# A change to a kernel

A Trainium2 kernel in raw Bass. Each change is traced through the code before it is run; then its result is given, and at the end why.

## The inputs

The reference program's inputs, by name, type and shape:

~~~text
x: float32 [2, 48, 48, 384]
L0_conv_in_proj_w: float32 [768, 384]
L0_conv_conv_w: float32 [768, 1, 3, 3]
L0_conv_conv_b: float32 [768]
L0_conv_x_proj_weight: float32 [4, 44, 192]
L0_conv_dt_projs_weight: float32 [4, 192, 12]
L0_conv_dt_projs_bias: float32 [4, 192]
L0_conv_A_logs: float32 [768, 16]
L0_conv_Ds: float32 [768]
L0_conv_out_norm_w: float32 [768]
L0_conv_out_norm_b: float32 [768]
L0_conv_out_proj_w: float32 [384, 768]
L1_conv_W_qkv: float32 [384, 1152]
L1_conv_gp_w: float32 [20, 384]
L1_conv_t_param: float32 [1]
L1_conv_W_proj: float32 [384, 384]
L3_conv_qkv_w: float32 [384, 1152]
L3_conv_qkv_b: float32 [1152]
L3_conv_proj_w: float32 [384, 384]
L3_conv_proj_b: float32 [384]
L3_conv_rel_pos_h: float32 [63, 64]
L3_conv_rel_pos_w: float32 [63, 64]
~~~

## The kernel

This version passes the check below. Parts that the changes do not touch are left out, as marked.

~~~python
import concourse.bass as bass
from concourse import mybir
from contextlib import ExitStack
F32 = mybir.dt.float32
BF16 = mybir.dt.bfloat16
ALU = mybir.AluOpType
ACT = mybir.ActivationFunctionType
AX = mybir.AxisListType
B, H, W, C = 2, 48, 48, 384
L = H * W
T = B * L
CT = C // 128
GN_GROUP = C // 32
CI = 2 * C
K = 4
D_IN = CI // K
NS = 16
R = 12
KINDS = 3
# ... lines 20 to 23 left out
BY, BX = 8, 16
NBX = W // BX
# ... lines 26 to 35 left out
    def sb(self, name, shape, dt=F32):
        return self.stack.enter_context(self.nc.sbuf_tensor(f"{self.name}_{name}", shape, dt))
    def psum(self, name, shape, dt=F32):
        return self.stack.enter_context(self.nc.psum_tensor(f"{self.name}_{name}", shape, dt))
    def sem(self, name):
        s = self.nc.alloc_semaphore(f"{self.name}_{name}")
        self.sems.append(s)
        return s
# ... lines 44 to 50 left out
def spans(total, width):
    return [(s, min(width, total - s)) for s in range(0, total, width)]
# ... lines 53 to 55 left out
        idn = ph.sb("idn", [128, 128])
        xcm = ph.sb("xcm", [128, CT, T])
        ps = [ph.psum(f"ps{r}", [128, CT, 128]) for r in range(2)]
        s_idn, s_turned, s_copied, s_stored = (ph.sem(n) for n in ("idn", "turned", "copied", "stored"))
# ... lines 60 to 64 left out
            def _(sp):
                sp.dma_start(idn[:, :], ident).then_inc(s_idn, 16)
                for r in range(2):
                    sp.dma_start(tok[:, r, :], x_v[r]).then_inc(s_tok[r], 16)
                with sp.Fori(1, T // 256) as i:
                    for r in range(2):
                        sp.wait_ge(s_turned, 2 * i + r - 1)
                        sp.dma_start(tok[:, r, :], x_v[2 * i + r]).then_inc(s_tok[r], 16)
                sp.wait_ge(s_copied, T // 128)
                sp.dma_start(xc.rearrange("(t p) n -> p t n", p=128), xcm[:, :, :]).then_inc(s_stored, 16)
                sp.wait_ge(s_stored, 16)
# ... lines 76 to 91 left out
            def _(dve):
                with dve.Fori(0, T // 256) as i:
                    for r in range(2):
                        dve.wait_ge(s_turned, 2 * i + r + 1)
                        dve.tensor_copy(xcm_v[:, :, 2 * i + r, :], ps[r][:, :, :]).then_inc(s_copied, 1)
# ... lines 97 to 100 left out
        idn = ph.sb("idn", [128, 128])
        ps = [ph.psum(f"ps{r}", [128, CT, 128]) for r in range(2)]
        s_idn, s_turned, s_copied = (ph.sem(n) for n in ("idn", "turned", "copied"))
        s_chn = [ph.sem(f"chn{r}") for r in range(2)]
        s_out = [ph.sem(f"out{r}") for r in range(2)]
        xc_v = xc.rearrange("(t p) (n w) -> n p t w", p=128, w=128)
        out_v = out.rearrange("(n p) c -> n p c", p=128)
        with nc.Block() as block:
            @block.sync
            def _(sp):
                sp.dma_start(idn[:, :], ident).then_inc(s_idn, 16)
                for r in range(2):
                    sp.dma_start(chn[:, r, :, :], xc_v[r]).then_inc(s_chn[r], 16)
                with sp.Fori(1, T // 256) as i:
                    for r in range(2):
                        sp.wait_ge(s_turned, 2 * i + r - 1)
                        sp.dma_start(chn[:, r, :, :], xc_v[2 * i + r]).then_inc(s_chn[r], 16)
# ... lines 118 to 145 left out
            def _(act):
                with act.Fori(0, T // 256) as i:
                    for r in range(2):
                        act.wait_ge(s_copied, 2 * i + r + 1)
                        act.dma_start(out_v[2 * i + r], tok[:, r, :]).then_inc(s_out[r], 16)
                for r in range(2):
                    act.wait_ge(s_out[r], 16 * (T // 256))
def rows_first(ap):
    return ap.rearrange("p (b y x) -> p y b x", b=NBX, y=BY)
def group_norm(nc, tag, xc, xn, gmat, blocks=False, eps=1e-5):
    NCH = 6
# ... lines 157 to 160 left out
        gm = ph.sb("gm", [128, CT, C])
        stats = ph.sb("stats", [128, CT, B, NCH, 6])
        mv = ph.sb("mv", [128, CT, B, 2])
        mean = ph.sb("mean", [128, CT, B])
        dev = ph.sb("dev", [128, CT, B])
        spread = ph.sb("spread", [128, CT, B])
        std = ph.sb("std", [128, CT, B])
        rstd = ph.sb("rstd", [128, CT, B])
        epsc = ph.sb("epsc", [128, 1])
        ps = ph.psum("ps", [128, 2, CT, B])
        s_gm, s_mv, s_mean, s_spread, s_var, s_std, s_xn, s_out, s_link = (
            ph.sem(n) for n in ("gm", "mv", "mean", "spread", "var", "std", "xn", "out", "link"))
        s_x = [ph.sem(f"x{t}") for t in range(CT)]
        xc_v = xc.rearrange("(t p) (b n) -> t p b n", p=128, b=B)
        xn_v = xn.rearrange("(t p) (b n) -> t p b n", p=128, b=B)
        with nc.Block() as block:
            @block.sync
            def _(sp):
                for t in range(CT):
                    sp.dma_start(x[:, t, :, :], xc_v[t]).then_inc(s_x[t], 16)
                sp.dma_start(gm[:, :, :], gmat.rearrange("(t p) c -> p t c", p=128)).then_inc(s_gm, 16)
                for t in range(CT):
                    sp.wait_ge(s_xn, B * NPIECE * (t + 1))
                    sp.dma_start(xn_v[t], xo[:, t, :, :]).then_inc(s_out, 16)
                sp.wait_ge(s_out, 16 * CT)
# ... lines 186 to 188 left out
                def link(ins):
                    chain[0] += 1
                    ins.then_inc(s_link, 1)
                    dve.wait_ge(s_link, chain[0])
# ... lines 193 to 234 left out
            def _(act):
                act.wait_ge(s_var, 1)
                act.activation(std[:, :, :], ps[:, 1, :, :], ACT.Sqrt, bias=epsc[:, :]).then_inc(s_std, 1)
PH, PW = H + 2, W + 2
CH = 8 * W
NC0 = L // CH
TAPS, CONV_B, SKIP, DT_B, A_LOG = 0, 9, 10, 11, 12
# ... lines 242 to 254 left out
        idn = ph.sb("idn", [128, 128])
        diag = ph.sb("diag", [128, 2, PE_TAPS, 128])
        pad = ph.sb("pad", [128, 2, PH, PW])
        ut = ph.sb("ut", [128, 2, L])
        sums = ph.sb("sums", [128, 2, CH])
        pi = [ph.psum(f"pi{r}", [128, CH]) for r in range(2)]
        pc = [ph.psum(f"pc{r}", [128, CH]) for r in range(2)]
        s_w, s_zero, s_projected, s_placed, s_diag, s_conv, s_taps, s_silu, s_out0, s_out1 = (
            ph.sem(n) for n in "w zero in pad diag conv taps u out0 out1".split())
        s_out = [s_out0, s_out1]
        s_x = [ph.sem(f"x{t}") for t in range(CT)]
        units = [(k, kind) for k in range(K) for kind in range(KINDS)]
# ... lines 267 to 385 left out
def scan_inputs(nc, u, w_x, w_dt, params, dt_out, du_out, b_out, c_out):
    HB = B * NS
# ... lines 388 to 393 left out
    units = [(k, t) for k in range(K) for t in range(KINDS)]
# ... lines 395 to 410 left out
        ps = ph.psum("ps", [128, 8, WC])
# ... lines 412 to 449 left out
            def _(pool):
                pool.memset(turn[:, :], -0.75 * 3 ** -0.5).then_inc(s_turn, 1)
# ... lines 452 to 558 left out
def selective_scan(nc, u, dt_in, du_in, b_in, c_in, params, sel, ident, y):
    HB = B * NS
    TH = 3
    HL = L // TH
# ... lines 563 to 567 left out
    with Phase(nc, "ss") as ph:
# ... lines 569 to 572 left out
        idn = ph.sb("idn", [128, 128])
# ... lines 574 to 579 left out
        ps = ph.psum("ps", [128, 8, 512])
# ... lines 581 to 583 left out
        s_pb, s_out = ([ph.sem(f"{n}{r}") for r in range(2)] for n in ("pb", "out"))
# ... lines 585 to 592 left out
        with nc.Block() as block:
# ... lines 594 to 598 left out
                def rows(k):
                    sp.dma_start(pb[:, k % 2, :], b_in[k]).then_inc(s_pb[k % 2], 16)
# ... lines 601 to 704 left out
            def _(act):
# ... lines 706 to 710 left out
                def decays(g, i, r):
                    k, t, h = thirds[g]
                    act.wait_ge(s_state, NS * g + RING * i + (r + RING - 1))
                    act.activation(decay[r % 2], dt[:, (KINDS * k + t) % 2, HL * h:HL * (h + 1)], ACT.Exp,
                                   scale=of_state(a_rate[:, k, t // 2, :], i, r)).then_inc(s_decay, 1)
# ... lines 716 to 774 left out
def norm_project(nc, y, norm_w, norm_b, w_out, xc, out, eps=1e-5):
    NT = CI // 128
    with Phase(nc, "np") as ph:
# ... lines 778 to 783 left out
        epsc = ph.sb("epsc", [128, 1])
        sq = ph.sb("sq", [128, NT, CH])
        yc = ph.sb("yc", [128, 3, NT, CH])
        std = ph.sb("std", [128, CH])
        rstd = ph.sb("rstd", [128, CH])
# ... lines 789 to 792 left out
        (s_w, s_ones, s_turned, s_mean, s_centred, s_squared, s_var, s_std, s_rstd, s_scaled, s_affine, s_projected, s_sum, s_out) = (
            ph.sem(n) for n in "w ones turned mean yc sq var std rstd scaled yn o sum out".split())
        s_y_loaded = [ph.sem(f"y{r}") for r in range(2)]
        s_x = [ph.sem(f"x{b}") for b in range(B)]
        N = B * NC0
        xc_v, out_v = (z.rearrange("(t p) (b n) -> b p t n", p=128, b=B) for z in (xc, out))
# ... lines 799 to 802 left out
        with nc.Block() as block:
# ... lines 804 to 821 left out
            def _(pool):
                pool.memset(ones[:, :], 1.0 / CI).then_inc(s_ones, 1)
                pool.memset(epsc[:, :], eps).then_inc(s_ones, 1)
                for m in range(N):
                    pool.wait_ge(s_rstd, m + 1)
                    for j in range(NT):
                        pool.tensor_tensor(yc[:, m % 3, j, :], yc[:, m % 3, j, :], rstd[:, :],
                                           ALU.mult).then_inc(s_scaled, 1)
            @block.vector
            def _(dve):
# ... lines 832 to 854 left out
                def invert(m):
                    dve.wait_ge(s_std, m + 1)
                    if m:
                        dve.wait_ge(s_scaled, NT * m)
                    dve.reciprocal(rstd[:, :], std[:, :]).then_inc(s_rstd, 1)
                def finish(m):
                    b, c = m // NC0, m % NC0
                    dve.wait_ge(s_x[b], 16)
                    for o in range(CT):
                        old = x[:, b, o, c * CH:(c + 1) * CH]
                        dve.wait_ge(s_projected, CT * m + o + 1)
                        dve.tensor_tensor(old, po[(CT * m + o) % 2][:, :], old, ALU.add).then_inc(s_sum, 1)
# ... lines 867 to 879 left out
            def _(act):
                act.wait_ge(s_w, 48)
                act.wait_ge(s_ones, 2)
                def squares(m):
                    if m:
                        act.wait_ge(s_var, m)
                    for j in range(NT):
                        act.wait_ge(s_centred, NT * m + j + 1)
                        act.activation(sq[:, j, :], yc[:, m % 3, j, :], ACT.Square).then_inc(s_squared, 1)
                def affine(m):
                    for j in range(NT):
                        act.wait_ge(s_scaled, NT * m + j + 1)
                        act.activation(yc[:, m % 3, j, :], yc[:, m % 3, j, :], ACT.Identity, scale=nw[:, j:j + 1],
                                       bias=nb[:, j:j + 1]).then_inc(s_affine, 1)
                squares(0)
                for m in range(N):
                    act.wait_ge(s_var, m + 1)
                    if m:
                        act.wait_ge(s_rstd, m)
                    act.activation(std[:, :], pv[:, :], ACT.Sqrt, bias=epsc[:, :]).then_inc(s_std, 1)
# ... lines 900 to 905 left out
            def _(pe):
# ... lines 907 to 918 left out
                def mean(m):
# ... lines 920 to 926 left out
                    last.then_inc(s_mean, 1)
                def variance(m):
                    pe.wait_ge(s_squared, NT * (m + 1))
                    if m:
                        pe.wait_ge(s_std, m)
                    for j in range(NT):
                        last = pe.matmul(pv[:, :], ones[:, :], sq[:, j, :], start=j == 0, stop=j == NT - 1)
                    last.then_inc(s_var, 1)
                mean(0)
                for m in range(N):
                    if (m + 1) % NC0:
                        mean(m + 1)
                    variance(m)
                    if m:
                        outputs(m - 1)
                    if m + 1 < N and (m + 1) % NC0 == 0:
                        mean(m + 1)
                outputs(N - 1)
# ... lines 945 to 1060 stand in the diff
                def link(ins):
# ... lines 1062 to 1102 stand in the diff
    if peel:
        for r in range(2):
            body(r, 0, r)
    with eng.Fori(1 if peel else 0, n // 2) as i:
        for r in range(2):
            body(2 * i + r, i, r)
def project_split(nc, tag, xn, w, scale, bias, parts, plain):
    with Phase(nc, f"ps{tag}") as ph:
        x = ph.sb("x", [128, CT, T])
        wt = ph.sb("wt", [128, 2, CT, 128])
        sc = ph.sb("sc", [128, 2 * CT])
        bi = ph.sb("bi", [128, 2 * CT])
# ... lines 1115 to 1117 left out
        ps = [ph.psum(f"ps{r}", [128, SWP]) for r in range(2)]
        s_aff, s_mm, s_y, s_p0, s_rest, s_p1, s_p2 = (
            ph.sem(n) for n in "affine matmul y part0 rest part1 part2".split())
        s_x = [ph.sem(f"x{t}") for t in range(CT)]
# ... lines 1122 to 1128 left out
        with nc.Block() as block:
            @block.sync
            def _(sp):
                sp.dma_start(sc[:, :], scale).then_inc(s_aff, 16)
                sp.dma_start(bi[:, :], bias).then_inc(s_aff, 16)
                for r in range(2):
                    sp.dma_start(wt[:, r, :, :], w_v[r]).then_inc(s_w[r], 16)
                for t in range(CT):
                    sp.dma_start(x[:, t, :], xn.rearrange("(t p) n -> t p n", p=128)[t]).then_inc(s_x[t], 16)
# ... lines 1138 to 1152 left out
            def _(pe):
                for t in range(CT):
                    pe.wait_ge(s_x[t], 16)
# ... lines 1156 to 1165 left out
            def _(dve):
                dve.sem_inc(s_y, 2)
                dve.wait_ge(s_aff, 32)
                def plain_chunk(j, i, r, c):
# ... lines 1170 to 1173 left out
                    dve.tensor_scalar(y[:, r, b, k * SWP:(k + 1) * SWP], ps[c % 2][:, :], cols(bi[:, :], 1)[:, j, :],
                                      cols(sc[:, :], 1)[:, j, :], ALU.add, ALU.mult).then_inc(s_y, 1)
                def rest_chunk(j, r, c):
# ... lines 1177 to 1180 left out
                    dve.tensor_tensor(rest[:, c % 2, :], y[:, r, b, k * SWP:(k + 1) * SWP],
                                      p[0][:, r, b, k * SWP:(k + 1) * SWP], ALU.subtract).then_inc(s_rest, 1)
# ... lines 1183 to 1190 left out
            def _(act):
                def body(j, i, r):
                    for c in range(NB):
                        b, k = c // NCP, c % NCP
                        part = slice(k * SWP, (k + 1) * SWP)
                        act.wait_ge(s_y, NB * j + (c + 3))
                        act.activation(p[0][:, r, b, part], y[:, r, b, part], ACT.Copy).then_inc(s_p0, 1)
                        act.wait_ge(s_rest, NB * j + (c + 1))
                        act.activation(p[1][:, r, b, part], rest[:, c % 2, :], ACT.Copy).then_inc(s_p1, 1)
                pairs(act, JOBS, body)
            @block.gpsimd
            def _(pool):
                def body(j, i, r):
                    for c in range(NB):
                        b, k = c // NCP, c % NCP
                        part = slice(k * SWP, (k + 1) * SWP)
                        pool.wait_ge(s_p1, NB * j + (c + 1))
                        pool.tensor_tensor(p[2][:, r, b, part], rest[:, c % 2, :], p[1][:, r, b, part],
                                           ALU.subtract).then_inc(s_p2, 1)
                pairs(pool, JOBS, body)
# ... lines 1211 to 1219 left out
def values(nc, tag, xn, w, bias, v, nh, dh):
    with Phase(nc, f"va{tag}") as ph:
# ... lines 1222 to 1226 left out
        ps = [ph.psum(f"ps{r}", [128, C]) for r in range(2)]
        s_w, s_xs, s_mm, s_vs = (ph.sem(n) for n in "w xs matmul vs".split())
        s_x = [ph.sem(f"x{b}") for b in range(B)]
        s_out = [ph.sem(f"out{r}") for r in range(2)]
# ... lines 1231 to 1249 left out
            def _(pool):
                def body(b, i, r):
                    pool.wait_ge(s_x[b], 16)
                    pool.wait_ge(s_mm, QT * b + 2 * i + (r + 1))
                    pool.tensor_copy(xs[:, r, :, :], x_t[:, :, b, 2 * i + r, :]).then_inc(s_xs, 1)
                tiles(pool, body)
# ... lines 1256 to 1268 left out
            def _(dve):
                dve.sem_inc(s_vs, 2)
                dve.wait_ge(s_w, 32)
                def body(b, i, r):
                    dve.wait_ge(s_mm, QT * b + 2 * i + (r + 3))
                    if b or not isinstance(i, int):
                        dve.wait_ge(s_out[r], 16 * (QT // 2 * b + i))
                    dve.tensor_tensor(vs[:, r, :], ps[r][:, :], bi[:, :], ALU.add).then_inc(s_vs, 1)
                tiles(dve, body, peel=True)
def project_out(nc, tag, att, w, bias, xc, out, sums=None, inverse=None):
    with Phase(nc, f"po{tag}") as ph:
# ... lines 1280 to 1283 left out
        ps = [ph.psum(f"ps{r}", [128, SWP]) for r in range(2)]
        s_w, s_mm, s_sum, s_out = (ph.sem(n) for n in "w matmul sum out".split())
        s_a = [ph.sem(f"a{b}") for b in range(B)]
        s_x = [ph.sem(f"x{b}") for b in range(B)]
        NB = CT * NCP
        if sums is not None:
            nhb = sums.shape[0]
            rows = B * C // nhb
# ... lines 1292 to 1297 left out
        xc_v, out_v = (z.rearrange("(t p) (b n) -> b p t n", p=128, b=B) for z in (xc, out))
        with nc.Block() as block:
# ... lines 1300 to 1345 left out
            def _(dve):
# ... lines 1347 to 1357 left out
                def body(b, i, m):
# ... lines 1359 to 1364 left out
                    if sums is not None:
                        old = xo.rearrange("p (y b x) -> p y b x", b=NBX, y=BY)
# ... lines 1367 to 1375 left out
    N = B * QT
    with Phase(nc, "gw") as ph:
        gp = ph.sb("gp", [128, CT, TG])
        idn = ph.sb("idn", [128, 128])
# ... lines 1380 to 1382 left out
        top = ph.sb("top", [128, 2, NH1])
# ... lines 1384 to 1390 left out
        ps = [ph.psum(f"ps{r}", [128, NH1, GP]) for r in range(2)]
# ... lines 1392 to 1396 left out
        s_out = ph.sem("out")
        q_v = q.rearrange("(b c p) (t w) -> b t p c w", b=B, p=128, w=128)
        out_v = parts.rearrange("a (b f p) n -> a f p b n", b=B, f=2)
# ... lines 1400 to 1450 left out
                def link(ins):
                    chain[0] += 1
                    ins.then_inc(s_tlink, 1)
                    dve.wait_ge(s_tlink, chain[0])
# ... lines 1455 to 1500 left out
            def _(pool):
                pool.sem_inc(s_p2, 1)
                def body(n, i, r):
                    pool.wait_ge(s_p1, n + 1)
                    pool.tensor_tensor(at(2, n), rest[:, :, :], at(1, n), ALU.subtract).then_inc(s_p2, 1)
                pairs(pool, N, body)
def relative(nc, q, relw, rel_w, rel_h):
    HEADS = 128 // D3
    N = B * NH3 // HEADS
# ... lines 1510 to 1514 left out
        ps = [ph.psum(f"ps{r}", [HEADS * H, 8, H]) for r in range(2)]
        s_rel, s_mm, s_p0, s_rest, s_p1, s_p2 = (ph.sem(n) for n in "rel matmul part0 rest part1 part2".split())
        s_q = [ph.sem(f"q{r}") for r in range(2)]
        s_out = [ph.sem(f"out{r}") for r in range(2)]
# ... lines 1519 to 1579 left out
            def _(act):
                for h in range(N):
                    r = h % 2
                    if h >= 2:
                        act.wait_ge(s_out[r], 16 * STORES * (h // 2))
                    for m in range(NC):
                        act.wait_ge(s_mm, NC * h + m + 1)
                        act.activation(at(r, 0, m), of(ps[m % 2][:, :, :], m), ACT.Copy).then_inc(s_p0, 1)
            @block.vector
            def _(dve):
                def split(n):
                    h, m = n // NC, n % NC
                    dve.wait_ge(s_p0, n + 1)
                    if n >= 2:
                        dve.wait_ge(s_p2, n - 1)
                    dve.tensor_tensor(of(rest[:, m % 2, :, :], m), of(ps[m % 2][:, :, :], m),
                                      at(h % 2, 0, m), ALU.subtract).then_inc(s_rest, 1)
# ... lines 1597 to 1606 left out
            def _(pool):
                for h in range(N):
                    for m in range(NC):
                        pool.wait_ge(s_p1, NC * h + m + 1)
                        pool.tensor_tensor(at(h % 2, 2, m), of(rest[:, m % 2, :, :], m), at(h % 2, 1, m),
                                           ALU.subtract).then_inc(s_p2, 1)
# ... lines 1613 to 1627 left out
def gated_attention(nc, nhb, dh, loads, score_sets, gate, v_dram, att_out, bias_dram, identb):
# ... lines 1629 to 1633 left out
    G = 128 // dh
# ... lines 1635 to 1657 left out
        bias = ph.sb("bias", [128, QT])
# ... lines 1659 to 1663 left out
        zero = ph.sb("zero", [128, 2])
# ... lines 1665 to 1667 left out
        ps = ph.psum("ps", [128, 8, 512])
# ... lines 1669 to 1683 left out
        def steps(eng, run, sums=nothing, logs=nothing, turn=nothing, flush=nothing, begin=nothing,
                  attend=nothing, end=nothing):
# ... lines 1686 to 1754 left out
            def _(pool):
                for r in range(3):
                    pool.memset(ops[score_sets[0][1]][bias_rows:bias_rows + 3, r, :], 1.0).then_inc(s_const, 1)
# ... lines 1758 to 1845 left out
                def sums(one):
                    act.wait_ge(s_diff, one.n + 1)
                    act.activation(ediff[:, :, :], diff[:, :, :], ACT.Exp).then_inc(s_ediff, 1)
# ... lines 1849 to 1866 left out
                def link(h, n, ins):
                    ins.then_inc(s_link, 1)
                    dve.wait_ge(s_link, N_LINK * h.n + n)
# ... lines 1870 to 1908 left out
                def sums(one):
                    dve.wait_ge(s_exped, CHUNKS * (one.n + 1) + NA)
                    dve.wait_ge(s_max_taken, CHUNKS * (one.n + 1))
                    link(one, 1, dve.tensor_reduce(nm[:, :], nmax[:, :, :], AX.X, ALU.min))
                    dve.tensor_tensor(diff[:, :, :], nm[:, :].unsqueeze(2).to_broadcast([128, QT, NC]),
                                      nmax[:, :, :], ALU.subtract).then_inc(s_diff, 1)
                    dve.wait_ge(s_ediff, one.n + 1)
                    link(one, 2, dve.tensor_tensor(ze[:, :, :], zsum[:, :, :], ediff[:, :, :], ALU.mult))
                    dve.tensor_reduce(z[:, :], ze[:, :, :], AX.X, ALU.add).then_inc(s_sum, 1)
# ... lines 1918 to 1933 left out
def relative_attention(nc, nhb, dh, q, k, plain_q, plain_k, rel_w, rel_h, v_dram, att_out, sum_out, bias_dram, ind, ind_a, identb):
    SW = 384
    QC = 768
    NQ = L // QC
# ... lines 1938 to 1945 left out
    G = 128 // dh
# ... lines 1947 to 1953 left out
    HROWS = HALF * BY
    A_BANK, B_BANK, O_BANK = 0, 2, 6
    units = [(h, c) for h in range(nhb) for c in range(NQ)]
    with Phase(nc, "at3") as ph:
# ... lines 1958 to 1977 left out
        ps = ph.psum("ps", [128, 8, 512])
# ... lines 1979 to 1989 left out
        with nc.Block() as block:
# ... lines 1991 to 2091 left out
            def _(pool):
                pool.memset(ones[:, :], 1.0).then_inc(s_zero, 1)
            @block.tensor
            def _(pe):
# ... lines 2096 to 2133 left out
                def keys(u, m):
                    h, c = units[u]
                    r, rk, b = u % 2, h % 2, QT * u + m
                    for sub in range(NSUB):
                        rows = slice(sub * dh, (sub + 1) * dh)
# ... lines 2139 to 2155 left out
                def sums(u, nxt):
                    pe.wait_ge(s_acc, (QT - 1) * (u + 1))
                    pe.wait_ge(s_max_taken, CHUNKS * min(nxt + 1, NU))
                    if u:
                        pe.wait_ge(s_zsb, u)
                    for g in range(GZ):
                        last = pe.matmul(ps[32 * g:32 * g + 32, A_BANK + 1, 0:ZW], ones[:, :],
                                         acc[:, u % 2, g * ZW:(g + 1) * ZW], start=True, stop=True, skip_group_check=True)
                    last.then_inc(s_zprod, 1)
                for u in range(-1, NU):
                    for m in range(QT):
                        before, after = steps(m)[:2], steps(m)[2:]
# ... lines 2168 to 2219 left out
            def _(dve):
                dve.memset(bparts[:, :], 0.0).then_inc(s_zero, 1)
                dve.wait_ge(s_zero, 2)
                N_LINK = 4
                def largest(u, a):
                    dve.wait_ge(s_scored, CHUNKS * u + a + 1)
                    if a == 0 and u:
                        dve.wait_ge(s_link, N_LINK * (u - 1) + 1)
                    dve.tensor_reduce(nmax[:, a // NKC, a % NKC:a % NKC + 1], bank(A_BANK + a % 2), AX.X, ALU.max,
                                      negate=True).then_inc(s_max_taken, 1)
                def bias(u):
                    def link(n, ins):
                        ins.then_inc(s_link, 1)
                        dve.wait_ge(s_link, N_LINK * u + n)
# ... lines 2234 to 2240 left out
                    dve.tensor_tensor(bparts[:, 2 * TQ:3 * TQ], rest[:, :], bparts[:, 1 * TQ:2 * TQ],
                                      ALU.subtract).then_inc(s_bias_parts, 1)
# ... lines 2243 to 2247 left out
                def add(u, m):
                    b = QT * u + m
                    dve.wait_ge(s_exped, b + 1)
                    if m == 1:
                        if u >= 2:
                            dve.wait_ge(s_zprod, u - 1)
                        dve.tensor_tensor(acc[:, u % 2, :], w[:, (b - 1) % WB, :], w[:, b % WB, :], ALU.add).then_inc(s_acc, 1)
                    else:
                        dve.wait_ge(s_acc, (QT - 1) * u + m - 1)
                        dve.tensor_tensor(acc[:, u % 2, :], acc[:, u % 2, :], w[:, b % WB, :], ALU.add).then_inc(s_acc, 1)
# ... lines 2258 to 2270 left out
def network(nc, a, out):
# ... lines 2272 to 2275 left out
    x0, x1, x2, x3, x4, xn = (dram(n, [C, T]) for n in "x0 x1 x2 x3 x4 xn".split())
    split = dram("split", [3, 2 * B * C, L], BF16)
    q, k = split[:, 0:B * C, :], split[:, B * C:, :]
    plain = dram("plain", [2 * B * C, L])
    attended = dram("attended", [B * C, L])
    to_channels(nc, a["x"], x0, a["ident"])
    u, y = dram("u", [K * KINDS, 128, L]), dram("y", [K * KINDS, 128, L])
    group_norm(nc, "0", x0, xn, a["group_mean"])
    dt, du = dram("dt", [K * KINDS, 128, L]), dram("du", [K * KINDS, 128, L])
    b_rows, c_rows = dram("b_rows", [K, 3 * B * NS, L], BF16), dram("c_rows", [K * B * NS, L])
    conv_inputs(nc, xn, a["w_in"], a["params0"], a["ident"], u)
    scan_inputs(nc, u, a["w_x"], a["w_dt"], a["params0"], dt, du, b_rows, c_rows)
    selective_scan(nc, u, dt, du, b_rows, c_rows, a["params0"], a["one_hot"], a["ident"], y)
    norm_project(nc, y, a["norm_w"], a["norm_b"], a["w_out"], x0, x1)
    v1 = dram("v1", [B * NH1, 128, QT, D1])
    g = dram("g", [3, B * NH1 * GP, L], BF16)
    turned1 = dram("turned1", [3 * QT, 128], BF16)
    group_norm(nc, "1", x1, xn, a["group_mean"])
    project_split(nc, "1", xn, a["w_qkv1"], a["scale1"], a["bias1"], split, plain)
    values(nc, "1", xn, a["w_qkv1"], a["zeros"], v1, NH1, D1)
    group_weights(nc, plain[0:B * C, :], a["gaussians"], a["t_param"], g, a["ident"])
    gated_attention(nc, B * NH1, D1,
                    dict(qa=pieces(q, (0, 1, 2), D1), qb=pieces(q, (0, 1, 0), D1),
                         ka=pieces(k, (0, 0, 0), D1), kb=pieces(k, (1, 1, 2), D1),
                         gi=pieces(g, (0, 1, 2, 0, 1, 0), GP), gj=pieces(g, (0, 0, 0, 1, 1, 2), GP)),
# ... lines 2301 to 2308 stand in the diff
    turned3 = dram("turned3", [3 * (QT // 3), 128], BF16)
    group_norm(nc, "3", x3, xn, a["group_mean"], blocks=True)
    project_split(nc, "3", xn, a["w_qkv3"], a["scale3"], a["bias3"], split, plain)
    values(nc, "3", xn, a["w_qkv3"], a["bias_v3"], v3, NH3, D3)
    relative(nc, plain[0:B * C, :], a["rel_table"], rel_w, rel_h)
    relative_attention(nc, B * NH3, D3, q, k, plain[0:B * C, :], plain[B * C:, :], rel_w, rel_h, v3, attended, sums, turned3, a["indicator"],
                       a["indicator_a"], a["ident_b"])
    project_out(nc, "3", attended, a["w_proj3"], a["bias_proj3"], x3, x4, sums, inverse)
    to_tokens(nc, x4, out, a["ident"])
def layouts(inputs):
    import numpy as np
    bfloat16 = mybir.dt.np(BF16)
    f = np.float32
    i = {n: np.asarray(z) for n, z in inputs.items()}
    a = dict(x=i["x"].reshape(T, C))
    group = np.arange(C) // GN_GROUP
    a["group_mean"] = (group[:, None] == group[None]).astype(f) / GN_GROUP
    a["ident"] = np.eye(128, dtype=f)
    a["ident_b"] = a["ident"].astype(bfloat16)
    a["zeros"] = np.zeros(C, f)
    chan = np.arange(C)
    lo = WIN_C // 2
    a["band"] = ((chan[:, None] >= chan[None] - lo) & (chan[:, None] < chan[None] - lo + WIN_C)).astype(f)
    count = np.array([sum(0 <= w + s < W for s in range(-(WIN_W // 2), WIN_W // 2 + 1)) for w in range(W)], f)
    a["window"] = np.tile(count, 8)
# ... lines 2334 to 2375 left out
    rows = np.minimum(2 * H - 2 - np.arange(2 * H - 1), i["L3_conv_rel_pos_h"].shape[0] - 1)
# ... lines 2377 to 2403 left out
~~~

## The check

Each version is built for the chip and then run in the instruction-level simulator with its race detector on. The run must end, and the outputs must be finite and agree with the reference within bounds. A version can fail by a data race, a semaphore race, a deadlock, NaN or inf, wrong values, a read of memory that it has not written, or a refusal by the build. The simulator fills memory that was never written with NaN and refuses most reads of bytes that still belong to an earlier tile.

## Change 1, to the kernel above

~~~diff
--- before.py
+++ after.py
@@ -945,116 +945,219 @@
 WIN_W = 5
 WIN_C = 20
 MAX_F32 = 3.4028234663852886e38
-def box_similarity(nc, xc, xn, out, band, norm):
+def norm_box(nc, xc, gmat, out, band, norm, ident, eps=1e-5):
+    NST = 6
     LO = WIN_W // 2
     WP = W + WIN_W - 1
     NCH, RW = 6, 8
     CW = RW * W
+    N = B * CT * NCH
     near = [[t for t in range(CT) if abs(t - o) <= 1] for o in range(CT)]
     with Phase(nc, "box") as ph:
-        xin = ph.sb("xin", [128, 2, L])
+        x = ph.sb("x", [128, CT, B, L])
+        gm = ph.sb("gm", [128, CT, C])
+        stats = ph.sb("stats", [128, CT, B, NST, 6])
+        mv = ph.sb("mv", [128, CT, B, 2])
+        mean = ph.sb("mean", [128, CT, B])
+        dev = ph.sb("dev", [128, CT, B])
+        spread = ph.sb("spread", [128, CT, B])
+        std = ph.sb("std", [128, CT, B])
+        rstd = ph.sb("rstd", [128, CT, B])
+        shift = ph.sb("shift", [128, CT, B])
+        epsc = ph.sb("epsc", [128, 1])
+        idn = ph.sb("idn", [128, 128])
         pad = ph.sb("pad", [128, 2, H, WP])
         pad2 = ph.sb("pad2", [128, 2, H, WP])
-        pair = ph.sb("pair", [128, H, WP - 1])
         pair2 = ph.sb("pair2", [128, H, WP - 1])
-        s1 = ph.sb("s1", [128, H, W])
-        s2 = ph.sb("s2", [128, H, W])
         num = ph.sb("num", [128, CT, L])
         den = ph.sb("den", [128, CT, L])
         bandm = ph.sb("bandm", [128, CT, C])
-        normt = ph.sb("normt", [128, RW, W])
-        xres = ph.sb("xres", [128, 2, L])
+        normt = ph.sb("normt", [128, W])
+        n32 = ph.sb("n32", [128, 2, CW])
+        d32 = ph.sb("d32", [128, 2, CW])
+        none = ph.sb("none", [128, 2, CW])
         dn = ph.sb("dn", [128, CW])
-        both = ph.sb("both", [128, CW])
-        none = ph.sb("none", [128, CW])
         rec = ph.sb("rec", [128, CW])
         top = ph.sb("top", [128, CW])
+        pg = ph.psum("pg", [128, 2, CT, B])
+        pst = [ph.psum(f"pst{r}", [128, RW, W]) for r in range(2)]
         psn = [ph.psum(f"psn{r}", [128, CW]) for r in range(2)]
         psd = [ph.psum(f"psd{r}", [128, CW]) for r in range(2)]
-        s_band, s_zero, s_padded, s_sum1, s_sum2, s_num, s_pe, s_div, s_link, s_pool = (
-            ph.sem(n) for n in "band zero padded sum1 sum2 num pe div link pool".split())
-        s_xin = [ph.sem(f"xin{r}") for r in range(2)]
-        s_res = [ph.sem(f"res{r}") for r in range(2)]
-        s_out = [ph.sem(f"out{r}") for r in range(2)]
-        s_done = ph.sem("done")
-        xc_v, xn_v, out_v = (a.rearrange("(t p) (b n) -> b t p n", p=128, b=B) for a in (xc, xn, out))
+        (s_gm, s_mv, s_mean, s_spread, s_var, s_std, s_shift, s_link, s_band, s_zero, s_padded, s_taps, s_num, s_den_v,
+         s_den_p, s_pool, s_both, s_none, s_pe, s_evicted, s_used, s_done, s_out) = (ph.sem(n) for n in (
+             "gm mv mean spread var std shift link band zero padded taps num denv denp pool both none pe evicted used "
+             "done out").split())
+        s_x = [[ph.sem(f"x{t}{b}") for b in range(B)] for t in range(CT)]
+        xc_v, out_v = (z.rearrange("(t p) (b n) -> t b p n", p=128, b=B) for z in (xc, out))
         units = [(b, t) for b in range(B) for t in range(CT)]
+        def rows(ap):
+            return ap.rearrange("p (h w) -> p h w", w=W)
+        def norm_rows():
+            return normt[:, :].unsqueeze(1).to_broadcast([128, H, W])
         with nc.Block() as block:
             @block.sync
             def _(sp):
+                for t in range(CT):
+                    for b in range(B):
+                        sp.dma_start(x[:, t, b, :], xc_v[t, b]).then_inc(s_x[t][b], 16)
+                sp.dma_start(gm[:, :, :], gmat.rearrange("(t p) c -> p t c", p=128)).then_inc(s_gm, 16)
+                sp.dma_start(idn[:, :], ident).then_inc(s_band, 16)
+                sp.dma_start(normt[:, :], norm[0:W].partition_broadcast(128)).then_inc(s_band, 16)
                 sp.dma_start(bandm[:, :, :], band.rearrange("(t p) c -> p t c", p=128)).then_inc(s_band, 16)
-                sp.dma_start(normt[:, :, :], norm.partition_broadcast(128)).then_inc(s_band, 16)
-                for u in range(2):
-                    sp.dma_start(xres[:, u, :], xc_v[units[u][0], units[u][1]]).then_inc(s_res[u], 16)
-                for u, (b, t) in enumerate(units):
-                    if u >= 2:
-                        sp.wait_ge(s_padded, 2 * (u - 1))
-                    sp.dma_start(xin[:, u % 2, :], xn_v[b, t]).then_inc(s_xin[u % 2], 16)
                 for u, (b, t) in enumerate(units):
                     sp.wait_ge(s_done, NCH * (u + 1))
-                    sp.dma_start(out_v[b, t], xres[:, u % 2, :]).then_inc(s_out[u % 2], 16)
-                    if u + 2 < len(units):
-                        sp.wait_ge(s_out[u % 2], 16 * (u // 2 + 1))
-                        sp.dma_start(xres[:, u % 2, :], xc_v[units[u + 2][0], units[u + 2][1]])\
-                          .then_inc(s_res[u % 2], 16)
-                for r in range(2):
-                    sp.wait_ge(s_out[r], 16 * (len(units) // 2))
+                    sp.dma_start(out_v[t, b], x[:, t, b, :]).then_inc(s_out, 16)
+                sp.wait_ge(s_out, 16 * len(units))
             @block.gpsimd
             def _(pool):
                 pool.memset(pad[:, :, :, :], 0.0).then_inc(s_zero, 1)
                 pool.memset(pad2[:, :, :, :], 0.0).then_inc(s_zero, 1)
-                for u, (b, t) in enumerate(units):
+                pool.wait_ge(s_band, 48)
+                count = [0]
+                def window(u, step):
+                    b, t = units[u]
                     q = pad2[:, u % 2, :, :]
-                    pool.wait_ge(s_padded, 2 * u + 2)
-                    if u:
-                        pool.wait_ge(s_sum2, u)
-                    pool.tensor_tensor(pair2[:, :, :], q[:, :, 0:WP - 1], q[:, :, 1:WP], ALU.add).then_inc(s_pool, 1)
-                    pool.wait_ge(s_pool, 2 * u + 1)
-                    pool.tensor_tensor(s2[:, :, :], pair2[:, :, 0:W], pair2[:, :, 2:W + 2], ALU.add).then_inc(s_pool, 1)
-                    pool.wait_ge(s_pool, 2 * u + 2)
-                    if b:
-                        pool.wait_ge(s_pe, CT * NCH * b)
-                    pool.tensor_tensor(den[:, t, :].rearrange("p (h w) -> p h w", w=W), s2[:, :, :],
-                                       q[:, :, 4:W + 4], ALU.add).then_inc(s_sum2, 1)
+                    dst = rows(den[:, t, :])
+                    if count[0]:
+                        pool.wait_ge(s_pool, count[0])
+                    if step == 0:
+                        pool.wait_ge(s_padded, 2 * u + 2)
+                        ins = pool.tensor_tensor(pair2[:, :, :], q[:, :, 0:WP - 1], q[:, :, 1:WP], ALU.add)
+                    elif step == 1:
+                        if b:
+                            pool.wait_ge(s_pe, NCH * min(t + 2, CT))
+                        ins = pool.tensor_tensor(dst, pair2[:, :, 0:W], pair2[:, :, 2:W + 2], ALU.add)
+                    elif step == 2:
+                        ins = pool.tensor_tensor(dst, dst, q[:, :, 4:W + 4], ALU.add)
+                    else:
+                        pool.tensor_tensor(dst, dst, norm_rows(), ALU.mult).then_inc(s_den_p, 1)
+                        return
+                    ins.then_inc(s_pool, 1)
+                    count[0] += 1
+                def empty(n):
+                    pool.wait_ge(s_evicted, n + 1)
+                    pool.tensor_tensor(none[:, n % 2, :], n32[:, n % 2, :], d32[:, n % 2, :], ALU.add).then_inc(s_both, 1)
+                    pool.wait_ge(s_both, n + 1)
+                    pool.tensor_scalar(none[:, n % 2, :], none[:, n % 2, :], 0.0, None, ALU.is_equal).then_inc(s_none, 1)
+                for step in range(4):
+                    window(2, step)
+                after = {12: [(3, 0)], 13: [(3, 1)], 14: [(3, 2)], 15: [(3, 3)], 16: [(4, 0)], 17: [(4, 1), (4, 2), (4, 3)],
+                         18: [(5, 0)], 19: [(5, 1)], 20: [(5, 2)], 21: [(5, 3)]}
+                for n in range(N):
+                    empty(n)
+                    for u, step in after.get(n, []):
+                        window(u, step)
+            @block.tensor
+            def _(pe):
+                pe.wait_ge(s_gm, 16)
+                pe.wait_ge(s_mv, CT * B)
+                for o in range(CT):
+                    for t in range(CT):
+                        last = pe.matmul(pg[:, 0, o, :], gm[:, t, o * 128:(o + 1) * 128], mv[:, t, :, 0],
+                                         start=t == 0, stop=t == CT - 1)
+                last.then_inc(s_mean, 1)
+                pe.wait_ge(s_spread, 1)
+                for o in range(CT):
+                    for t in range(CT):
+                        last = pe.matmul(pg[:, 1, o, :], gm[:, t, o * 128:(o + 1) * 128], spread[:, t, :],
+                                         start=t == 0, stop=t == CT - 1)
+                last.then_inc(s_var, 1)
+                pe.wait_ge(s_band, 48)
+                def taps(u, c):
+                    q = NCH * u + c
+                    pe.wait_ge(s_padded, 2 * u + 1)
+                    if q >= 2:
+                        pe.wait_ge(s_num, q - 1)
+                    for d in range(WIN_W):
+                        last = pe.matmul(pst[q % 2][:, :, :], idn[:, :], pad[:, u % 2, RW * c:RW * c + RW, d:d + W],
+                                         start=d == 0, stop=d == WIN_W - 1)
+                    last.then_inc(s_taps, 1)
+                def ratio(b, o, c):
+                    n = NCH * (CT * b + o) + c
+                    far = near[o][-1]
+                    pe.wait_ge(s_num, NCH * (CT * b + far) + c + 1)
+                    if b == 0:
+                        pe.wait_ge(s_den_v, 2)
+                    if b or far == 2:
+                        pe.wait_ge(s_den_p, CT * b + far - 1)
+                    if n >= 2:
+                        pe.wait_ge(s_evicted, n - 1)
+                    for ps, src in ((psn, num), (psd, den)):
+                        for t in near[o]:
+                            last = pe.matmul(ps[n % 2][:, :], bandm[:, t, o * 128:(o + 1) * 128],
+                                             src[:, t, c * CW:(c + 1) * CW], start=t == near[o][0], stop=t == near[o][-1])
+                    last.then_inc(s_pe, 1)
+                for b in range(B):
+                    if b == 0:
+                        for c in range(NCH):
+                            taps(0, c)
+                    for c in range(NCH):
+                        taps(CT * b + 1, c)
+                    for c in range(NCH):
+                        taps(CT * b + 2, c)
+                        ratio(b, 0, c)
+                    for c in range(NCH):
+                        ratio(b, 1, c)
+                    for c in range(NCH):
+                        if b + 1 < B:
+                            taps(CT * (b + 1), c)
+                        ratio(b, 2, c)
             @block.scalar
             def _(act):
+                act.wait_ge(s_var, 1)
+                act.activation(std[:, :, :], pg[:, 1, :, :], ACT.Sqrt, bias=epsc[:, :]).then_inc(s_std, 1)
                 act.wait_ge(s_zero, 2)
-                def square(u):
+                act.wait_ge(s_shift, 1)
+                def pads(u):
                     b, t = units[u]
-                    act.wait_ge(s_sum1, u + 1)
-                    if b:
-                        act.wait_ge(s_pe, CT * NCH * b)
-                    act.activation(num[:, t, :].rearrange("p (h w) -> p h w", w=W), s1[:, :, :],
+                    if u >= 2:
+                        act.wait_ge(s_taps, NCH * (u - 1))
+                        if u <= 3:
+                            act.wait_ge(s_den_v, u - 1)
+                        else:
+                            act.wait_ge(s_den_p, u - 3)
+                    old = rows(x[:, t, b, :])
+                    act.activation(pad[:, u % 2, :, LO:LO + W], old, ACT.Identity, scale=rstd[:, t, b:b + 1],
+                                   bias=shift[:, t, b:b + 1]).then_inc(s_padded, 1)
+                    act.wait_ge(s_padded, 2 * u + 1)
+                    act.activation(pad2[:, u % 2, :, LO:LO + W], pad[:, u % 2, :, LO:LO + W], ACT.Square).then_inc(s_padded, 1)
+                def square(u, c):
+                    b, t = units[u]
+                    act.wait_ge(s_taps, NCH * u + c + 1)
+                    if b and c == 0:
+                        act.wait_ge(s_pe, NCH * min(t + 2, CT))
+                    act.activation(rows(num[:, t, c * CW:(c + 1) * CW]), pst[(NCH * u + c) % 2][:, :, :],
                                    ACT.Square).then_inc(s_num, 1)
-                for u, (b, t) in enumerate(units):
-                    x = xin[:, u % 2, :].rearrange("p (h w) -> p h w", w=W)
-                    act.wait_ge(s_xin[u % 2], 16 * (u // 2) + 16)
-                    if u >= 2:
-                        act.wait_ge(s_sum1, u - 1)
-                        act.wait_ge(s_sum2, u - 1)
-                    act.activation(pad[:, u % 2, :, LO:LO + W], x, ACT.Copy).then_inc(s_padded, 1)
-                    act.activation(pad2[:, u % 2, :, LO:LO + W], x, ACT.Square).then_inc(s_padded, 1)
-                    if u:
-                        square(u - 1)
-                square(len(units) - 1)
-            @block.tensor
-            def _(pe):
-                pe.wait_ge(s_band, 32)
-                n = 0
+                def evict(n):
+                    act.wait_ge(s_pe, n + 1)
+                    if n >= 2:
+                        act.wait_ge(s_used, n - 1)
+                    act.activation(n32[:, n % 2, :], psn[n % 2][:, :], ACT.Copy)
+                    act.activation(d32[:, n % 2, :], psd[n % 2][:, :], ACT.Copy).then_inc(s_evicted, 1)
+                pads(0)
+                pads(1)
                 for b in range(B):
-                    pe.wait_ge(s_num, CT * (b + 1))
-                    pe.wait_ge(s_sum2, CT * (b + 1))
-                    for o in range(CT):
+                    if b == 0:
                         for c in range(NCH):
-                            if n >= 2:
-                                pe.wait_ge(s_div, n - 1)
-                            for ps, src in ((psn, num), (psd, den)):
-                                for t in near[o]:
-                                    last = pe.matmul(ps[n % 2][:, :], bandm[:, t, o * 128:(o + 1) * 128],
-                                                     src[:, t, c * CW:(c + 1) * CW],
-                                                     start=t == near[o][0], stop=t == near[o][-1])
-                            last.then_inc(s_pe, 1)
-                            n += 1
+                            square(0, c)
+                        pads(2)
+                    for c in range(NCH):
+                        square(CT * b + 1, c)
+                    if b == 0:
+                        pads(3)
+                    else:
+                        pads(5)
+                    for c in range(NCH):
+                        square(CT * b + 2, c)
+                        evict(NCH * CT * b + c)
+                    if b == 0:
+                        pads(4)
+                    for c in range(NCH):
+                        evict(NCH * (CT * b + 1) + c)
+                    for c in range(NCH):
+                        if b + 1 < B:
+                            square(CT * (b + 1), c)
+                        evict(NCH * (CT * b + 2) + c)
             @block.vector
             def _(dve):
                 chain = [0]
@@ -1062,41 +1165,47 @@
                     chain[0] += 1
                     ins.then_inc(s_link, 1)
                     dve.wait_ge(s_link, chain[0])
-                def sums(u):
-                    q = pad[:, u % 2, :, :]
+                dve.memset(epsc[:, :], eps)
+                for t in range(CT):
+                    for b in range(B):
+                        dve.wait_ge(s_x[t][b], 16)
+                        for c, (s, width) in enumerate(spans(L, L // NST)):
+                            last = dve.bn_stats(stats[:, t, b, c, :], x[:, t, b, s:s + width])
+                link(last)
+                for t in range(CT):
+                    for b in range(B):
+                        dve.bn_aggr(mv[:, t, b, :], stats[:, t, b, :, :].rearrange("p n s -> p (n s)")).then_inc(s_mv, 1)
+                dve.wait_ge(s_mean, 1)
+                dve.wait_ge(s_mv, CT * B)
+                link(dve.tensor_copy(mean[:, :, :], pg[:, 0, :, :]))
+                link(dve.tensor_tensor(dev[:, :, :], mv[:, :, :, 0], mean[:, :, :], ALU.subtract))
+                link(dve.tensor_tensor(dev[:, :, :], dev[:, :, :], dev[:, :, :], ALU.mult))
+                dve.tensor_tensor(spread[:, :, :], dev[:, :, :], mv[:, :, :, 1], ALU.add).then_inc(s_spread, 1)
+                dve.wait_ge(s_std, 1)
+                link(dve.reciprocal(rstd[:, :, :], std[:, :, :]))
+                dve.scalar_tensor_tensor(shift[:, :, :], mean[:, :, :], -1.0, rstd[:, :, :], ALU.mult, ALU.mult)\
+                   .then_inc(s_shift, 1)
+                dve.wait_ge(s_band, 48)
+                for u in range(2):
+                    q, dst = pad2[:, u, :, :], rows(den[:, u, :])
                     dve.wait_ge(s_padded, 2 * u + 2)
-                    link(dve.tensor_tensor(pair[:, :, :], q[:, :, 0:WP - 1], q[:, :, 1:WP], ALU.add))
-                    if u:
-                        dve.wait_ge(s_num, u)
-                    link(dve.tensor_tensor(s1[:, :, :], pair[:, :, 0:W], pair[:, :, 2:W + 2], ALU.add))
-                    dve.tensor_tensor(s1[:, :, :], s1[:, :, :], q[:, :, 4:W + 4], ALU.add).then_inc(s_sum1, 1)
-                    dve.wait_ge(s_sum1, u + 1)
-                def divide(u, c, n):
-                    if n == 0:
-                        dve.wait_ge(s_band, 32)
-                    res = xres[:, u % 2, c * CW:(c + 1) * CW]
-                    dve.wait_ge(s_pe, n + 1)
-                    link(dve.tensor_tensor(dn[:, :], psd[n % 2][:, :], normt[:, :, :].rearrange("p r w -> p (r w)"),
-                                           ALU.mult))
-                    link(dve.tensor_tensor(both[:, :], psn[n % 2][:, :], dn[:, :], ALU.add))
-                    link(dve.tensor_scalar(none[:, :], both[:, :], 0.0, None, ALU.is_equal))
-                    dve.tensor_tensor(dn[:, :], dn[:, :], none[:, :], ALU.add).then_inc(s_link, 1)
+                    link(dve.tensor_tensor(dst, q[:, :, 0:W], q[:, :, 1:W + 1], ALU.add))
+                    for d in range(2, WIN_W):
+                        link(dve.tensor_tensor(dst, dst, q[:, :, d:d + W], ALU.add))
+                    dve.tensor_tensor(dst, dst, norm_rows(), ALU.mult).then_inc(s_den_v, 1)
+                for n in range(N):
+                    (b, o), c = units[n // NCH], n % NCH
+                    res = x[:, o, b, c * CW:(c + 1) * CW]
+                    dve.wait_ge(s_none, n + 1)
+                    dve.tensor_tensor(dn[:, :], d32[:, n % 2, :], none[:, n % 2, :], ALU.add).then_inc(s_link, 1)
                     chain[0] += 1
-                    dve.tensor_tensor(top[:, :], psn[n % 2][:, :], none[:, :], ALU.add).then_inc(s_div, 1)
+                    dve.tensor_tensor(top[:, :], n32[:, n % 2, :], none[:, n % 2, :], ALU.add).then_inc(s_used, 1)
                     dve.wait_ge(s_link, chain[0])
                     link(dve.reciprocal(rec[:, :], dn[:, :]))
-                    dve.wait_ge(s_div, n + 1)
+                    dve.wait_ge(s_used, n + 1)
                     link(dve.tensor_tensor(top[:, :], top[:, :], rec[:, :], ALU.mult))
                     dve.scalar_tensor_tensor(res, top[:, :], MAX_F32, res, ALU.min, ALU.add).then_inc(s_done, 1)
                     dve.wait_ge(s_done, n + 1)
-                for b in range(B):
-                    for t in range(CT):
-                        sums(CT * b + t)
-                    for o in range(CT):
-                        u = CT * b + o
-                        dve.wait_ge(s_res[u % 2], 16 * (u // 2) + 16)
-                        for c in range(NCH):
-                            divide(u, c, NCH * u + c)
 SWP = 384
 NCP = L // SWP
 def pairs(eng, n, body, peel=False):
@@ -2301,8 +2410,7 @@
                     [("qa", "ka", 3 * D1), ("qb", "kb", 3 * D1)], ("gi", "gj", 6 * GP), v1, attended, turned1,
                     a["ident_b"])
     project_out(nc, "1", attended, a["w_proj1"], a["zeros"], x1, x2)
-    group_norm(nc, "2", x2, xn, a["group_mean"])
-    box_similarity(nc, x2, xn, x3, a["band"], a["window"])
+    norm_box(nc, x2, a["group_mean"], x3, a["band"], a["window"], a["ident"])
     v3 = dram("v3", [B * NH3, 128, QT, D3])
     rel_w, rel_h = dram("rel_w", [B * NH3, NBX, REL_W, L], BF16), dram("rel_h", [B * NH3, 2, REL_H, L], BF16)
     sums, inverse = dram("sums", [B * NH3, L]), dram("inverse", [B * NH3, L])
~~~

### Trace

1. The diff in order.
 - `box_similarity` becomes `norm_box`; `group_norm "2"` and its `xn` round trip go.
 - New tiles: `x`, `gm`, the statistics tiles, `shift`, `epsc`, `idn`, `n32`, `d32`, two-slot `none`. PSUM: `pg`, `pst[2]`, `psn[2]`, `psd[2]`.
 - Sync: six x loads, `gm`, three loads on `s_band`, six stores.
 - Pool: window sums for units 2 to 5 (`s_pool`, `s_den_p`) and `empty(n)` (`s_both`, `s_none`).
 - PE: group means, `taps` into `pst`, `ratio` into `psn`/`psd`.
 - ACT: `pads`, `square`, `evict`. DVE: statistics, `den` for units 0 and 1, division. `network` calls it once.

2. Space. `x` is 55296 bytes per partition, `pad` and `pad2` 19968 each, `num` and `den` 27648 each, `pair2` 9792. The rest is about 25 KB, so the total is near 185 KB against the roughly 208 KiB that the Trainium skill's SBUF page leaves. PSUM holds seven tensors, none above 1536 bytes. One bank each makes seven of eight. The names in the semaphore tuple and in the string both count 23.

3. Is anything in the preamble read before it is written? `s_band` gets 3 × 16 = 48 and every wait asks 48. `x` is awaited per (t, b) by DVE, and ACT reads it only after `s_shift`, which follows those waits. `mv` reaches PE through `s_mv` 6. `mean` is copied after `s_mean`; the second matmul group waits for `s_spread`, so PE does not write the `pg` bank while DVE reads it. `rstd` is linked before `shift`. The formula x·rstd − mean·rstd is the group norm.

4. `dve.memset(epsc[:, :], eps)` carries no increment. Can ACT read it early? ACT waits for `s_var`, then PE for `s_spread`, which a much later DVE instruction raises after several full waits. The Trainium skill's page on TensorE calls ACT and DVE strict FIFO, so the memset is behind that signal. The same order carries the earlier `bn_stats` behind `link(last)`.

5. `pads(u)`: halos come from the Pool memsets, and ACT waits for `s_zero` 2. The Square reads `pad` after `wait_ge(s_padded, 2 * u + 1)`, a same-engine read with its own wait. Reuse: u=2 waits `s_taps` 6 and `s_den_v` 1; u=3 waits 12 and 2; u=4 waits 18 and `s_den_p` 1 (unit 2); u=5 waits 24 and 2 (unit 3). Each names the earlier user of slot u%2, both of `pad` and of `pad2`.

6. `taps` and `square`: q=0 and 1 are free; q=2 waits `s_num` 1, meaning square 0 is done with `pst[0]`; the last, q=35, waits 34. Squares run in unit order 0, 1, 2, 3, 4, 5, so counts name the right chunks. Five shifted identity matmuls sum positions d to d+W, the old five-tap sum.

7. Is `num` or `den` overwritten while `ratio` reads it? Unit 3 (t=0) waits `s_pe` 12. `num[:, 0]` is used by o=0 and o=1, whose n are 0 to 11: closed. Units 4 and 5 wait 18, all of batch 0. Pool uses the same expression before step 1, its first write of `den`. In the other direction, `ratio(0,0)` asks `s_num` 7+c and `s_den_v` 2; `ratio(0,1)` adds `s_den_p` 1. `ratio(1,0)` asks `s_num` 25+c and `s_den_p` 3, units 3 and 4; `ratio(1,1)` asks 31+c and 4. All match their producers.

8. Pool chains its own steps. Window step 0 gives `pair2`, step 1 waits `s_pool`, then step 2 and step 3; step 3 waits on step 2's count. `empty` waits `s_both` n+1 between its two operations. The GPSIMD page asks for a semaphore where another core's partitions are read; waits stand here anyway. All Pool operands are SBUF, including the evicted `n32` and `d32`.

9. Slots of `n32`, `d32`, `none`. `evict(2)` waits `s_used` 1. DVE at n=0 reads `d32` and `none`, then `n32` and `none`, and the second raises `s_used`. The first read has only a `s_link` increment: can ACT overwrite `d32[0]` under it? DVE is FIFO and the first operation precedes the one that signals, so by completion of the second it has ended. Likewise the unsignalled `n32` copy lies before the `d32` copy that raises `s_evicted`. `empty(2)` waits `s_evicted` 3, which already stands behind `s_used` 1. PE reuses `psn[0]` at n=2 after `s_evicted` 1.

10. Deadlock, start. ACT does pads 0 and 1, and DVE can produce `s_den_v` 1 and 2 from them. Squares 0 run with taps 0; pads(2) gets `s_taps` 6. Squares 1, then pads(3) with 12. Pool's first `window(2, ·)` needs `s_padded` 6, given by pads(2). Square(2,0) and evict(0) meet taps(2,0) and ratio(0,0,0). evict(2) needs DVE n=0, which needs Pool `empty(0)`, which needs evict(0): available. pads(4) needs taps 18 and `s_den_p` 1: available.

11. Deadlock, middle. square(3,0) waits `s_pe` 12; PE has issued ratio(0,1,5) before taps(3,0), and ACT has evicted 6 to 11. Pool window(3) finishes after `empty(15)`, before evict(17)'s consumers, so pads(5), which comes after evict(17) and squares 4, gets `s_den_p` 2. square(4,0) asks `s_pe` 18, reached before taps(4,0) is issued. window(4) completes after `empty(17)` and gives 3, needed by ratio(1,0,0), n=18. window(5,0) asks `s_padded` 12, and pads(5) precedes evict(18). window(5,3) follows `empty(21)`, giving 4 before n=24. Last: evict(35) waits `s_used` 34, from n=33. No cycle.

12. Values. The width factor depends on w only while the band sums channels, so scaling `den` before the band matmul commutes. `norm[0:W]` is one period of the 8-fold tile, equal for each row. The DVE taps 0 to 4 and Pool's pair form agree. `res` is raw `x`; DVE overwrites unit u only after the evicted ratio, which follows the squares and hence pads(u). DVE's `dn`, `rec` and `top` each have a wait before their next read. Stores wait `s_done` 6(u+1), and the end waits 96.

13. Weighing. No line leads to a failure. The riskiest access is ACT's rewrite of `d32[:, n % 2, :]` behind a signal carried by the next DVE instruction; `act.wait_ge(s_used, n - 1)` with DVE's order closes it. The same dependence on in-order completion for `n32` and `epsc` is the residual risk of a reported race. The forecast is a pass.

Verdict before the run: it passes the check (chance of passing: 82 in 100).

### Result

The version passed the check. It also gave the right result on a Trainium2 chip.

## Why change 1 passed

A near version failed with a data race:

~~~text
RaceCondition: Single-core race (core 0)
WRITE(box_both) without proper synchronization with prior op READ(box_both) which is Pool instruction #1220, but this WRITE is only synchronized with Pool instructions through #1219.
Prior Instruction I-68814 :  PL TensorScalarPtr wait:S[box_both]>=1 out=[dt.float32@box_none_set:[[768, 128], [1, 384]]] in=[dt.float32@box_both_set:[[384, 128], [1, 384]], 0] op0=AluOpType.is_equal reverse0=False op1=AluOpType.bypass reverse1=False apply_transpose=False is_tensor_scalar_addr=False is_scalar_tensor_tensor=False is_tensor_tensor_scan=False negate_second_output=False  update:S[box_none]++1
[cut]
~~~

From that version to this one:

~~~diff
--- before.py
+++ after.py
@@ -977,5 +977,4 @@
         d32 = ph.sb("d32", [128, 2, CW])
         none = ph.sb("none", [128, 2, CW])
-        both = ph.sb("both", [128, CW])
         dn = ph.sb("dn", [128, CW])
         rec = ph.sb("rec", [128, CW])
@@ -1038,7 +1037,7 @@
                 def empty(n):
                     pool.wait_ge(s_evicted, n + 1)
-                    pool.tensor_tensor(both[:, :], n32[:, n % 2, :], d32[:, n % 2, :], ALU.add).then_inc(s_both, 1)
+                    pool.tensor_tensor(none[:, n % 2, :], n32[:, n % 2, :], d32[:, n % 2, :], ALU.add).then_inc(s_both, 1)
                     pool.wait_ge(s_both, n + 1)
-                    pool.tensor_scalar(none[:, n % 2, :], both[:, :], 0.0, None, ALU.is_equal).then_inc(s_none, 1)
+                    pool.tensor_scalar(none[:, n % 2, :], none[:, n % 2, :], 0.0, None, ALU.is_equal).then_inc(s_none, 1)
                 for step in range(4):
                     window(2, step)
~~~

The closest risk is buffer reuse inside Pool's `empty(n)`.

In the near version both Pool operations shared one `both`. `empty(1)` began with only `pool.wait_ge(s_evicted, n + 1)`, and `evict(1)` waits for `s_pe` 2, not for Pool. The message names the `TensorScalarPtr` with `wait:S[box_both]>=1`, the n=0 compare, as the unordered READ (#1220), and says that the WRITE was ordered only through #1219. The writer is not named; it is likely the add of `empty(1)`. Even for n ≥ 2 the chain through `s_evicted` and `s_used` reaches only the compare of n−2.

Now the add writes `none[:, n % 2, :]`. The earlier compare on that slot belongs to n−2. `pool.wait_ge(s_evicted, n + 1)` stands behind `act.wait_ge(s_used, n - 1)`, which DVE raises after `dve.wait_ge(s_none, n + 1)` of its own n−2, so after that compare and DVE's reads. For n=2 these are `s_evicted` 3, `s_used` 1, `s_none` 1. `pool.wait_ge(s_both, n + 1)` orders the in-place read after the add.

The deciding rule, that Pool's program order alone does not order a write after a read, comes from the message; the Trainium skill's GPSIMD page likewise denies that consecutive Pool instructions are a barrier between cores. The near version on a chip: not run.

The trace in hindsight. The forecast was right. Step 9 decided it: "`empty(2)` waits `s_evicted` 3, which already stands behind `s_used` 1" is the chain that protects `none`, though the link through `s_none` 1 back to Pool's own compare was left unsaid. Step 8 gave the `s_both` wait inside `empty`. 

The recounted totals hold: 23 names in the semaphore tuple (the six of `s_x` come on top), seven PSUM tensors, about 185 KB, `s_pe` 12 and 18, `s_den_p` 1 to 4, end wait 96. The result settles step 13's doubt in the simulator: in-order completion on ACT and DVE covers the unsignalled `n32` copy, the `dn` read of `d32` and the `epsc` memset. The chip gave the right result too.

To carry over. When a Pool scratch buffer is reused across iterations, find for each rewrite a wait chain that reaches the Pool instruction which last read that slot; a wait for the earlier producer, or for another engine's fresh data, need not reach it.
